# A change to a kernel

A Trainium2 kernel in raw Bass. Each change is traced through the code before it is run; then its result is given, and at the end why.

## The inputs

The reference program's inputs, by name, type and shape:

~~~text
x: float32 [3125, 96]
src: int32 [100000]
dst: int32 [100000]
edge_attr_16: float32 [100000, 16]
L0_gnn_bias1: float32 [96]
L0_gnn_bias2: float32 [96]
L0_gnn_gamma: float32 [96]
L0_gnn_beta: float32 [96]
L1_gnn_W_self1: float32 [96, 96]
L1_gnn_W_neigh1: float32 [96, 96]
L1_gnn_b1: float32 [96]
L1_gnn_W_self2: float32 [96, 96]
L1_gnn_W_neigh2: float32 [96, 96]
L1_gnn_b2: float32 [96]
L2_gnn_W1: float32 [96, 96]
L2_gnn_att_src1: float32 [96]
L2_gnn_att_dst1: float32 [96]
L2_gnn_b1: float32 [96]
L2_gnn_W2: float32 [96, 96]
L2_gnn_att_src2: float32 [96]
L2_gnn_att_dst2: float32 [96]
L2_gnn_b2: float32 [96]
L2_gnn_gn_weight: float32 [96]
L2_gnn_gn_bias: float32 [96]
L2_gnn_gn_mean_scale: float32 [96]
~~~

## The kernel

This version passes the check below. Parts that the changes do not touch are left out, as marked.

~~~python
from collections import namedtuple
from contextlib import ExitStack, contextmanager
import concourse.bass as bass
from concourse import mybir
F32, F16 = mybir.dt.float32, mybir.dt.float16
I32 = mybir.dt.int32
ALU = mybir.AluOpType
ACT = mybir.ActivationFunctionType
AX = mybir.AxisListType.X
P = 128
N = 3125
E = 100000
C = 96
NT = -(-N // P)
NP = NT * P
LAST = N - (NT - 1) * P
G = 5
NG = NT // G
# ... lines 19 to 39 left out
LOADS = (4, 8, 16, 24, 36, 36, 36, 36)
# ... lines 41 to 74 left out
def semaphores(nc, k, phase, names):
    held = namedtuple(phase, names)(*[nc.alloc_semaphore(f"{phase}_{n}") for n in names.split()])
# ... lines 77 to 88 left out
def centre_rows(nc, k, dve, g, centred):
    return dve.tensor_tensor(tiles(k.H, g), tiles(k.X, g), across(group(k.mean0, g)), ALU.subtract).then_inc(centred, 1)
# ... lines 91 to 103 left out
def build_adjacency(nc, k, d, c):
    def sb(name, shape, dt):
        return c.enter_context(nc.sbuf_tensor(name, shape, dt))
    def sem(name):
        k.held.append(nc.alloc_semaphore(name))
# ... lines 109 to 173 left out
    def _(sp):
        for part, array in zip((dst[0:EVEN, :], dst[EVEN:EP, :]), pieces(d.dst)):
            sp.dma_start(part, array).then_inc(dst_in, 16)
# ... lines 177 to 185 left out
        for part, array in zip((code_f[0:EVEN, :], code_f[EVEN:EP, :]), pieces(d.keys[1, LEAD:LEAD + E])):
            sp.dma_start(array, part).then_inc(keys_out, 16)
# ... lines 188 to 203 left out
    def _(pool):
# ... lines 205 to 218 left out
        pool.tensor_copy(k.ident_h[:, :], k.ident[:, :]).then_inc(idents, 1)
# ... lines 220 to 223 left out
    def _(dve):
# ... lines 225 to 269 left out
        def hot(load, q):
# ... lines 271 to 273 left out
            dve.tensor_tensor(hot_row[:, h, :, :].rearrange("p n (a b) -> p n a b", b=2),
# ... lines 275 to 277 left out
                              .to_broadcast([P, QUAD * WT, P // 2, 2]), ALU.is_equal).then_inc(hot_ready, 1)
            for b in range(WT - 1):
                at = first + b * QUAD
                dve.tensor_tensor(hot_codes(h, b).rearrange("p w (a b) -> p w a b", b=2),
# ... lines 282 to 284 left out
                                  .to_broadcast([P, QUAD, WIDE[b] // 2, 2]), ALU.is_equal).then_inc(hot_ready, 1)
# ... lines 286 to 354 left out
    def _(pe):
        n = NS // SLICES
        def keep_busy(times):
            for _ in range(times):
                nc.tensor.matmul(keys_ps[:, 0:NW], bound[:, 0:P], bound[:, :], start=True, stop=True)
# ... lines 360 to 369 left out
        def turn(load):
            rows = 2 * LOADS[load]
# ... lines 372 to 443 left out
    def _(act):
        for part, array in zip((src[0:EVEN, :], src[EVEN:EP, :]), pieces(d.src)):
            act.dma_start(part, array).then_inc(src_in, 16)
        act.preload_act_table(ACT.Copy)
        act.wait_ge(dst_in, 32)
        nc.scalar.activation(dst_scaled, dst, ACT.Copy, scale=HALF * NT).then_inc(scaled_ready, 1)
        act.wait_ge(rows_ready, 1)
        nc.scalar.activation(row_f, row_i, ACT.Copy).then_inc(rows_f_ready, 1)
        act.wait_ge(rows_f_ready, 1)
        for part, array in zip((row_f[0:EVEN, :], row_f[EVEN:EP, :]), pieces(d.keys[0, LEAD:LEAD + E])):
            act.dma_start(array, part).then_inc(keys_out, 16)
# ... lines 455 to 484 left out
        for p in range(PAIRS):
# ... lines 486 to 490 left out
            nc.scalar.activation(k.ADJ[:, :, 2 * p * W:2 * (p + 1) * W].rearrange("p t (b o) -> p t b o", o=W),
                                 counts_of(2 * (p % HELD), 2), ACT.Copy, scale=UNIT).then_inc(stored, 1)
# ... lines 493 to 498 left out
        with act.If(again):
            act.sem_inc(g_stored, 1)
            with act.Fori(0, NW) as w:
                act.wait_ge(g_window_done, w + 1)
                nc.scalar.activation(k.ADJ[:, :, bass.ds(w * W, W)].unsqueeze(2),
                                     counts_of(0, 1), ACT.Copy, scale=UNIT).then_inc(g_stored, 1)
# ... lines 505 to 511 left out
CHUNK = 4
CW = CHUNK * P
BC = C + 1
BIG = 3.0e38
BN_EPS = GN_EPS = 1e-5
def tiles(ap, g, n=G):
    return ap[:, g * n:(g + 1) * n, :] if isinstance(g, int) else ap[:, bass.ds(g * n, n), :]
# ... lines 519 to 524 left out
def part(y, q, g):
    return tiles(y, g)[:, :, q * C:(q + 1) * C]
def pe_aggregate(k, nc, pe, s, y, y_ready, reads, cols, after, drained=None, between=None, delayed=False):
# ... lines 528 to 553 left out
def keep_busy(nc, k, bank, times):
    for _ in range(times):
        nc.tensor.matmul(k.ps[:, bank, 0:P], k.ident_h[:, :], k.ident_h[:, :], start=True, stop=True)
def act_high(nc, k, g, high, y):
    nc.scalar.activation(part(y, 0, g), tiles(k.H, g), ACT.Copy, scale=SCALE).then_inc(high, 1)
def dve_low(nc, k, dve, g, high, y_ready, y):
    dve.wait_ge(high, g + 1)
# ... lines 561 to 570 left out
def row_variance(nc, k, dve, s, g):
    dve.wait_ge(s.row_moments, G * (g + 1))
    dve.tensor_scalar(group(k.row_dev, g), tiles(k.moments, g)[:, :, 1], LN_EPS, None, ALU.add).then_inc(s.variance, 1)
def row_scales(nc, k, dve, s, g):
    dve.wait_ge(s.deviation, g + 1)
    dve.reciprocal(group(k.row_scale, g), group(k.row_dev, g)).then_inc(s.row_scale, 1)
# ... lines 577 to 614 left out
def convolutions(nc, k, d, c, block):
    s = semaphores(nc, k, "c1", "chain vectors columns centred value high "
                   "y_ready summed emptied in_clipped in_root factor h_ready tiles_turned measured var_h dev_h affine gated back")
    u = semaphores(nc, k, "c2", "value high y_ready summed emptied added biased next_high next_y " + ROW_NAMES)
    w = semaphores(nc, k, "weights", "loads turned copied")
# ... lines 620 to 625 left out
    turned, logits = k.ps[0:C, 3, 256:256 + 2 * C], k.ps[0:C, 3, 256 + 2 * C:260 + 2 * C]
# ... lines 627 to 644 left out
    def _(dve):
# ... lines 646 to 656 left out
        def degrees(n, first, end):
            dve.wait_ge(s.emptied, 2 * end)
            chain(dve.tensor_scalar(k.in_deg[:, first:end], k.in_deg[:, first:end], 1.0, None, ALU.max))
            dve.reciprocal(k.inv_deg[:, first:end], k.in_deg[:, first:end]).then_inc(s.in_clipped, 1)
# ... lines 661 to 670 left out
        for j in range(NT):
# ... lines 672 to 674 left out
            add_parts(nc, k, tiles(k.H, j, 1), j % G).then_inc(s.emptied, 1)
# ... lines 676 to 692 left out
        dve.wait_ge(w.turned, 4)
        for n in range(2):
            dve.tensor_copy(k.att_weights[n][:, 0:C], turned[:, n * C:(n + 1) * C]).then_inc(w.copied, 1)
# ... lines 696 to 700 left out
        for g in range(NG):
            dve.wait_ge(s.back, g + 1)
            dve.tensor_tensor(tiles(k.H, g), back(g), across(group(k.out_norm, g)), ALU.mult).then_inc(u.value, 1)
# ... lines 704 to 712 left out
        for j in range(NT + 6):
            if j < NT:
                dve.wait_ge(u.summed, j + 1)
                add_parts(nc, k, tiles(k.H, j, 1), j % G).then_inc(u.emptied, 1)
# ... lines 717 to 735 left out
        for n, (first, end) in enumerate(zip((0, *FINISHED), FINISHED)):
# ... lines 737 to 763 left out
    def _(pe):
# ... lines 765 to 772 left out
        pe.wait_ge(s.high, 1)
# ... lines 774 to 779 left out
        for n in range(2):
            nc.tensor.transpose(turned[:, n * C:(n + 1) * C], w_in[:, n, :], k.ident[0:C, 0:C]).then_inc(w.turned, 1)
            nc.tensor.matmul(logits[:, 2 * n:2 * n + 2], w_in[:, n, :], a_in[:, n, :], start=True, stop=True).then_inc(w.turned, 1)
# ... lines 783 to 798 left out
def sage(nc, k, d, c, block):
# ... lines 800 to 807 left out
    HT = work(C, 4 * P)
    w_squares, HT = HT[:, 0:2 * C], HT.rearrange("p (a q) -> p a q", a=2)
    w1, w2 = (work(C, 2 * C) for n in range(2))
    b1, b2 = (work(P, C) for n in range(2))
    b1_column, parts, size = work(C, 1), work(C, 2), work(P, 4)
# ... lines 813 to 815 left out
    def _(sp):
# ... lines 817 to 822 left out
        for g in range(NG):
            sp.dma_start(d.kept_adj[g * G * P:(g + 1) * G * P, :].rearrange("(t p) q -> p t q", p=P), tiles(k.ADJ, g)).then_inc(u.adj_stored, 16)
        for g in range(NG):
            sp.wait_ge(u.normal, G * (g + 1))
            sp.dma_start(tiles(d.residual, g), tiles(k.H, g)).then_inc(u.stored, 16)
# ... lines 828 to 832 left out
    def _(dve):
# ... lines 834 to 836 left out
        chain(dve.tensor_reduce(parts[:, 0:1], w_squares, axis=AX, op=ALU.add))
        chain(dve.tensor_tensor(parts[:, 1:2], b1_column[:, :], b1_column[:, :], ALU.mult))
        nc.vector.scalar_tensor_tensor(out=parts[:, 0:1], in0=parts[:, 0:1], scalar=2.0 * C, in1=parts[:, 1:2],
                                       op0=ALU.mult, op1=ALU.add).then_inc(s.parts_ready, 1)
        def weights():
# ... lines 842 to 844 left out
            chain(dve.reciprocal(size[:, 2:3], size[:, 1:2]))
# ... lines 846 to 848 left out
        def mean_of(j, v):
            out = A[:, j % 3, :]
            dve.wait_ge(v.summed, j + 1)
            if j >= 3:
                dve.wait_ge(v.turned, j - 2)
# ... lines 854 to 856 left out
        def output_1(j):
            dve.wait_ge(s.product, j + 1)
            dve.tensor_tensor(k.H[:, j, :], k.ps[:, PRODUCT + j % 2, 0:C], b1[:, :], ALU.add).then_inc(s.added, 1)
        weights()
        for j in range(NT + 2):
# ... lines 862 to 865 left out
            if BIASED_FROM <= j < BIASED_FROM + NG:
# ... lines 867 to 869 left out
                dve.tensor_tensor(tiles(k.X, g), tiles(k.X, g), down(b2[:, :], G), ALU.add).then_inc(s.biased, 1)
            if j >= 2 * G and j % G == 0:
                dve_low(nc, k, dve, j // G - 2, s.high, u.y_ready, k.Y)
        dve_low(nc, k, dve, NG - 1, s.high, u.y_ready, k.Y)
# ... lines 874 to 891 left out
    def _(act):
        act.wait_ge(s.bound, 1)
        nc.scalar.activation(size[:, 1:2], size[:, 0:1], ACT.Sqrt).then_inc(s.bound_root, 1)
        def copy_turned(j, v):
            act.wait_ge(v.turned, j + 1)
            if j >= 2:
                act.wait_ge(v.product, j - 1)
            nc.scalar.activation(HT[:, j % 2, :], k.ps[0:C, TURNED, 0:2 * P], ACT.Copy).then_inc(v.copied, 1)
        def relu(g):
            act.wait_ge(s.added, G * (g + 1))
            nc.scalar.activation(tiles(k.H, g), tiles(k.H, g), ACT.Relu).then_inc(s.relu, 1)
            act.wait_ge(s.relu, g + 1)
            act_high(nc, k, g, s.high, k.Y)
# ... lines 905 to 918 left out
    def _(pe):
        def turn(j, v):
# ... lines 921 to 923 left out
            nc.tensor.transpose(k.ps[0:C, TURNED, 0:P], A[:, j % 3, :], k.ident[:, :])
            nc.tensor.transpose(k.ps[0:C, TURNED, P:2 * P], k.H[:, j, :], k.ident[:, :]).then_inc(v.turned, 1)
        def multiply(j, v, w):
# ... lines 927 to 930 left out
            nc.tensor.matmul(bank, HT[:, j % 2, 0:P], w[:, 0:C], start=True, stop=False)
            nc.tensor.matmul(bank, HT[:, j % 2, P:2 * P], w[:, C:2 * C], start=False, stop=True).then_inc(v.product, 1)
# ... lines 933 to 941 left out
        def bound(g):
            if g == NG - 2:
                pe.wait_ge(s.parts_ready, 1)
                nc.tensor.matmul(k.ps[:, PRODUCT, 0:1], k.ones[0:C, :], parts[:, 0:1], start=True,
                                 stop=True).then_inc(s.total_ready, 1)
        first, second = step(s, w1), step(u, w2)
# ... lines 948 to 952 left out
def load_destinations(k, d, sp, ch, done):
    sp.dma_start(k.spare[:, ch % 2 * G * P:(ch % 2 + 1) * G * P].rearrange("p (t q) -> p t q", q=P),
                 d.a_dst[ch * G:(ch + 1) * G, :].unsqueeze(0).to_broadcast([P, G, P])).then_inc(done, 16)
def prepare_attention(nc, k, d, c, block, name, layer):
    first = layer == 0
    s = semaphores(nc, k, name, "chain turned copied leaked product emptied_d emptied_a exp_ready t_ready high_ready low_ready "
                   "sized ad_turned ad_copied ad_stored row_0 row_1 extremes ex_turned ex_diag ex_rows looped diagonal_kept")
    weights = k.att_weights[layer]
    ext = k.ext
# ... lines 962 to 968 stand in the diff
    k.row_ready = s.row_0, s.row_1
    def largest(dve, g):
        source = tiles(k.Hg, g) if g < NG - 1 else products(g)
        if g < NG - 1:
# ... lines 973 to 975 left out
    def scaled(dve, g):
        dve.wait_ge(s.emptied_a, g + 1)
        dve.wait_ge(s.exp_ready, 2 * (g + 1))
        if g == 0 and first:
            dve.wait_ge(k.residual_stored, NG * 16)
        if g == 0 and first:
            dve.wait_ge(s.turned, 2)
        for a in range(2):
            if g:
                dve.wait_ge(s.low_ready, 2 * (g - 1) + a + 1)
            dve.tensor_tensor(scratch[a], tiles(k.Hg, g)[:, :, 0:BC], group(factors[a], g).unsqueeze(2).to_broadcast([P, G, BC]),
                              ALU.mult).then_inc(s.t_ready, 1)
    def low(dve, g):
        for a in range(2):
            dve.wait_ge(s.high_ready, 2 * g + a + 1)
            into = tiles(features[a], g)
            nc.vector.scalar_tensor_tensor(out=into[:, :, BC:2 * BC], in0=scratch[a], scalar=FEATURE_SCALE, in1=into[:, :, 0:BC],
                                           op0=ALU.mult, op1=ALU.subtract).then_inc(s.low_ready, 1)
    def high(act, g):
        if g == 0 and first:
            act.wait_ge(k.x_stored, 16)
        for a in range(2):
            act.wait_ge(s.t_ready, 2 * g + a + 1)
            nc.scalar.activation(tiles(features[a], g)[:, :, 0:BC], scratch[a], ACT.Copy, scale=FEATURE_SCALE).then_inc(s.high_ready, 1)
# ... lines 1000 to 1004 left out
    def _(sp):
        if first:
            sp.wait_ge(s.looped, 2)
            for from_tile, end, blocks in diagonal(k, 0, NT):
                sp.dma_start(d.kept_diagonal[:, from_tile:end, :], blocks).then_inc(s.diagonal_kept, 16)
# ... lines 1010 to 1019 stand in the diff
    @block.vector
    def _(dve):
        chain = Chain(dve, s.chain)
        def evict(g):
            dve.wait_ge(s.product, g + 1)
            dve.tensor_copy(group(k.a_d, g), products(g)[:, :, C + 1])
            dve.tensor_copy(group(k.a_s, g), products(g)[:, :, C]).then_inc(s.emptied_d, 1)
        chain(dve.memset(k.Hg[:, :, C:C + 1], 1.0))
        if first:
            dve.wait_ge(k.adj_stored, NG * 16)
            for from_tile, end, blocks in diagonal(k, 0, NT):
                dve.tensor_tensor(blocks, blocks, k.loops_h[:, :].unsqueeze(1).to_broadcast([P, end - from_tile, P]),
                                  ALU.add).then_inc(s.looped, 1)
        def leaky(g):
            dve.wait_ge(s.copied, g + 1)
            h = HT[g % len(HT)]
            nc.vector.scalar_tensor_tensor(out=h, in0=h, scalar=0.01, in1=h, op0=ALU.mult, op1=ALU.max).then_inc(s.leaked, 1)
        if not first:
            for g in range(len(HT)):
                leaky(g)
        for g in range(NG):
            evict(g)
            if 2 <= g < NG - 1:
                low(dve, g - 2)
            if 1 <= g < NG - 1:
                scaled(dve, g - 1)
# ... lines 1046 to 1049 left out
        dve.wait_ge(s.emptied_d, NG)
        chain.later(dve.tensor_scalar(k.s3[:, :], k.a_s[:, :], -1.0, None, ALU.mult))
        chain(dve.tensor_scalar(k.s2[:, :], k.a_d[:, :], -1.0, None, ALU.mult))
        chain.later(dve.tensor_tensor(k.s2[:, :], k.s2[:, :], k.a_d[:, :], ALU.max))
# ... lines 1054 to 1060 left out
        low(dve, NG - 3)
# ... lines 1062 to 1064 left out
        dve.tensor_scalar(ext[0:4, 5:9], k.ident[0:4, 0:4], ext[0:4, 4:5], None, ALU.mult).then_inc(s.ex_diag, 1)
        scaled(dve, NG - 2)
        dve.wait_ge(s.ex_rows, 1)
        chain.later(dve.tensor_copy(ext[:, 16:18], k.ps[:, 7, 0:2]))
# ... lines 1069 to 1082 stand in the diff
        if first:
            act.preload_act_table(ACT.Exp)
        def factor(g):
            act.wait_ge(s.emptied_d, g + 1)
            for a, scale in ((0, 1.0), (1, SLOPE)):
                nc.scalar.activation(group(factors[a], g), group(k.a_s, g), ACT.Exp, scale=scale).then_inc(s.exp_ready, 1)
        def empty(g):
            act.wait_ge(s.product, g + 1)
            nc.scalar.activation(tiles(k.Hg, g)[:, :, 0:C], products(g)[:, :, 0:C], ACT.Copy).then_inc(s.emptied_a, 1)
        def normalised(g, out, function, scale, shift):
            for t, a, z in turned_spans(g * G, (g + 1) * G):
# ... lines 1094 to 1099 stand in the diff
                normalised(g, HT[g], ACT.Identity, k.scale, k.shift).then_inc(s.copied, 1)
            act.preload_act_table(ACT.Exp)
        for g in range(NG):
            if first:
                act.wait_ge(s.turned, g + 1)
                if g >= 2:
                    act.wait_ge(s.product, g - 1)
                nc.scalar.activation(HT[g % 2], turned_banks(g), ACT.Copy).then_inc(s.copied, 1)
            elif g == 1:
                act.wait_ge(s.product, 1)
                normalised(NG - 1, HT[0], ACT.Identity, k.scale, k.shift).then_inc(s.copied, 1)
            if g >= 1:
                factor(g - 1)
# ... lines 1113 to 1123 stand in the diff
        def turn(g):
            pe.wait_ge(k.h_ready, G * (g + 1))
            if g >= 2:
                pe.wait_ge(s.copied, g - 1)
            for t in range(G):
                last = nc.tensor.transpose(turned_banks(g)[:, t * P:(t + 1) * P], k.H[:, g * G + t, :], k.ident[:, :])
            last.then_inc(s.turned, 1)
        def multiply(g):
            pe.wait_ge(s.copied if first else s.leaked, g + 1)
            if g >= 2:
                pe.wait_ge(s.emptied_d, g - 1)
                pe.wait_ge(s.emptied_a, g - 1)
            for t in range(G):
                last = nc.tensor.matmul(k.ps[:, 4 + g % 2, t * (C + 2):(t + 1) * (C + 2)], HT[g % len(HT)][:, t * P:(t + 1) * P],
                                        weights, start=True, stop=True)
            last.then_inc(s.product, 1)
        def busy_until(bank, *events):
            for event, count, times in events:
                pe.wait_ge(event, count)
                keep_busy(nc, k, bank, times)
        for g in range(NG + 1):
            if g < NG and first:
                turn(g)
            if g == 1 and first:
                busy_until(7, (k.x_added, NT, 14), (k.h_ready, NT - 4, 12), (k.h_ready, NT - 2, 12), (k.h_ready, NT, 12))
            if g >= 1:
# ... lines 1150 to 1160 stand in the diff
SLOPE = 0.2
NC = NT // CHUNK
SHIFT_STEPS, ROUND = 5, 6
CHUNKS, STRIDE = 8, 3
# ... lines 1165 to 1169 left out
STEEP = 1e30
BANKS, FIRST_BANK = 8, 4
AHEAD, BEHIND, BEHIND_LAST = 4, 4, 3
EARLY, LATE = (0, 1, 2), (0, 1)
# ... lines 1174 to 1179 stand in the diff
DRAINED = (6, 6, 8, 9, 11)
TURN_FROM, MEASURE_AT, MEASURED_EARLY = 10, (18, 22), 2
HELD_BACK = 4
def load_back(k, d, sp):
    for g in range(NG):
        sp.dma_start(tiles(k.R, g), tiles(d.residual, g)).then_inc(k.r_back, 16)
    for g in range(NG):
        sp.dma_start(tiles(k.X, g), tiles(d.kept_x, g)).then_inc(k.x_back, 16)
def diagonal(k, first, end):
# ... lines 1189 to 1191 left out
    return [(first, full, most)] + ([(full, NT, adj[:, full * (NP + P):NT * NP].unsqueeze(1))] if end == NT else [])
def reload_chunk(k, d, sp, m):
    for n, a in enumerate([m] + [a for a in range(NG) if a != m]):
# ... lines 1195 to 1198 left out
    for first, end, blocks in diagonal(k, m * G, (m + 1) * G):
# ... lines 1200 to 1202 left out
def turn_chunk(k, d, sp, m, first=0, end=NG):
# ... lines 1204 to 1206 left out
def attend(nc, k, d, name, b, last=False, passed=()):
    with ExitStack() as c:
        t = semaphores(nc, k, name, "chain exact_max over_ready under_ready used bank_done first_out both_out z_ready sum_ready "
                       "h_written row_0 row_1 exact_larger step_ready vectors tiles_turned measured")
        exact_names = "chain max_ready max_turned uv_ready diag_ready rows_ready exp_ready prob_ready used out_copied out_turned small h_written larger"
        s = namedtuple(name + "_exact", exact_names)(*t[0:len(exact_names.split())])
        own = c.enter_context(nc.sbuf_tensor(f"{name}_masks", [P, OWN * SLOT], F32))
# ... lines 1214 to 1216 left out
        vectors = c.enter_context(nc.sbuf_tensor(f"{name}_vectors", [P, 3 * CHUNK + G], F32))
        peak, u, v = (vectors[:, n * CHUNK:(n + 1) * CHUNK] for n in range(3))
        rz = vectors[:, 3 * CHUNK:]
        block = c.enter_context(nc.Block())
        diag = k.spare[:, 0:2 * CW].rearrange("p (a q) -> p a q", a=2)
# ... lines 1222 to 1225 left out
        def exact_vector(dve):
# ... lines 1227 to 1243 left out
            def shifts(ch, n):
                dve.wait_ge(s.max_turned, ch + 1)
                ad, pk, uu, vv = k.a_d[:, nodes(ch, n)], peak[:, 0:n], u[:, 0:n], v[:, 0:n]
# ... lines 1247 to 1270 left out
            def write(ch, n):
                dve.wait_ge(s.out_turned, ch + 1)
                sums = k.ps[:, TURN, 0:n * (C + 1)].rearrange("p (b q) -> p b q", q=C + 1)
                chain(dve.reciprocal(rz[:, 0:n], sums[:, :, C]))
                out = k.H[:, nodes(ch, n), :]
                dve.tensor_tensor(out, sums[:, :, 0:C], rz[:, 0:n].unsqueeze(2).to_broadcast([P, n, C]), ALU.mult).then_inc(s.h_written, 1)
# ... lines 1277 to 1287 left out
            chain(dve.reciprocal(ext[:, 5:6], k.unscale[:, 0:1]))
# ... lines 1289 to 1304 left out
        def exact_gpsimd(pool):
            for row_in in k.row_ready:
                pool.wait_ge(row_in, 16)
            def diagonals(ch, n):
                pool.wait_ge(s.uv_ready, ch + 1)
                for a, of in ((0, u), (1, v)):
                    pool.tensor_tensor(diag[:, a, 0:n * P].rearrange("p (b q) -> p b q", q=P),
                                       k.ident[:, :].unsqueeze(1).to_broadcast([P, n, P]),
                                       of[:, 0:n].unsqueeze(2).to_broadcast([P, n, P]), ALU.mult).then_inc(s.diag_ready, 1)
            with pool.Fori(0, CHUNKS) as ch:
                diagonals(ch, CHUNK)
        def exact_scalar(act):
            def exponentials(ch, n):
# ... lines 1318 to 1326 left out
                nc.scalar.activation(out_sb[0:C + 1, 0:n * P], k.ps[0:C + 1, OUT, 0:n * P], ACT.Copy).then_inc(s.out_copied, 1)
            with act.Fori(0, CHUNKS) as ch:
                exponentials(ch, CHUNK)
        def exact_tensor(pe):
            def turn_maxima(ch, n):
                pe.wait_ge(s.max_ready, ch + 1)
                for b in range(n):
                    last = nc.tensor.transpose(k.ps[:, TURN, b * P:(b + 1) * P], odd[:, b * P:(b + 1) * P], k.ident[:, :])
                last.then_inc(s.max_turned, 1)
            def rows(ch, n):
# ... lines 1337 to 1340 left out
            def turn_output(ch, n):
                pe.wait_ge(s.out_copied, ch + 1)
                for b in range(n):
                    last = nc.tensor.transpose(k.ps[:, TURN, b * (C + 1):(b + 1) * (C + 1)],
                                               out_sb[0:C + 1, b * P:(b + 1) * P], k.ident[0:C + 1, 0:C + 1])
# ... lines 1346 to 1351 left out
            def chunk(ch, n):
                turn_maxima(ch, n)
                rows(ch, n)
# ... lines 1355 to 1358 left out
            pe.wait_ge(s.h_written, CHUNKS)
# ... lines 1360 to 1362 left out
        dead, free_h = flat(k.Hg), flat(k.H[:, :, :])
        row = [k.spare[:, n * WIDTH:(n + 1) * WIDTH] for n in range(2)]
        parts = dead[:, SLOT:SLOT + G * 2 * BC].rearrange("p (t f) -> p t f", f=2 * BC)
        steps = NG * NT
        units = []
        for ch in range(NG):
            sizes = [1] * SINGLES[ch] + [MOST_TILES] * ((NT - SINGLES[ch]) // MOST_TILES)
            units += [(ch, sum(sizes[:n]), size) for n, size in enumerate(sizes)]
        unit_at = [u for u, (ch, first, n) in enumerate(units) for i in range(n)]
        def end_of(u):
            ch, first, n = units[u]
            return ch * NT + first + n
        def mask_slots():
            slots = [(own[:, SLOT * n:SLOT * (n + 1)], NG) for n in range(OWN)]
# ... lines 1377 to 1383 stand in the diff
                held_to[m] = end_of(u)
            return given
        over_slots = mask_slots()
        def step_of(x):
            at = (x - (end_of(unit_at[x]) - units[unit_at[x]][2])) * MASK
            return over_slots[unit_at[x]][0][:, at:at + MASK].bitcast(mybir.dt.bfloat16)
        def masks(u, dt):
            return over_slots[u][0][:, 0:units[u][2] * MASK].bitcast(dt).rearrange("p (n q) -> p n q", q=WIDTH)
        def over_of(x):
            return masks(unit_at[x], F16)[:, x - end_of(unit_at[x]) + units[unit_at[x]][2], :]
# ... lines 1394 to 1398 left out
        def counts_of(u):
            ch, first, n = units[u]
# ... lines 1401 to 1420 left out
        def small_vector(dve):
            def over(u):
                ch, first, n = units[u]
                dve.wait_ge(t.step_ready, end_of(u))
# ... lines 1425 to 1427 left out
            def under(u):
                dve.wait_ge(t.over_ready, u + 1)
                dve.tensor_tensor(counts_of(u), counts_of(u), masks(u, F16), ALU.subtract).then_inc(t.under_ready, 1)
            def add(ch, q):
# ... lines 1432 to 1443 stand in the diff
            for u, (ch, first, n) in enumerate(units):
                drains = [q for q in range(G) if ch and first <= DRAINED[q] < first + n]
                if drains:
                    under(u)
                    for q in drains:
                        add(ch - 1, q)
                if u + 1 < len(units):
# ... lines 1451 to 1458 stand in the diff
            measure(nc, k, dve, t.tiles_turned, t.measured, MEASURED_EARLY)
            for q in range(G):
                add(NG - 1, q)
            write(NG - 1)
# ... lines 1463 to 1477 stand in the diff
                j = ch * G + q
                if ch and q == 0:
                    act.wait_ge(t.h_written, ch)
                if q < G - 1:
                    act.wait_ge(t.bank_done, ch * (G - 1) + q + 1)
                else:
                    act.wait_ge(t.used, (ch + 1) * NT)
                nc.scalar.activation(parts[:, q, :], bank_of(j)[:, 0:2 * BC], ACT.Copy, scale=k.in_norm[:, j:j + 1]).then_inc(t.first_out, 1)
            for x in range(steps):
# ... lines 1487 to 1492 stand in the diff
            for q in range(G):
                first_out(NG - 1, q)
        def small_tensor(pe):
            def product(ch, i, q):
                j = ch * G + q
                x = ch * NT + i
                bank = bank_of(j)
                nc.tensor.matmul(bank[:, 0:2 * BC], over_of(x)[:, q * P:(q + 1) * P], features[0][:, i, :], start=i == 0, stop=False)
                return nc.tensor.matmul(bank[:, 2 * BC:4 * BC], under_of(x)[:, q * P:(q + 1) * P], features[1][:, i, :], start=False,
# ... lines 1502 to 1507 stand in the diff
                    j = ch * G + q
                    if i == 0 and j >= BANKS:
                        pe.wait_ge(t.both_out, j + 1 - BANKS)
                    end = product(ch, i, q)
                    if q == G - 1:
# ... lines 1513 to 1520 stand in the diff
                        use(ch, i, blocks)
                end = NT - (BEHIND if ch < NG - 1 else BEHIND_LAST)
                for i in range(AHEAD, end):
                    use(ch, i, range(G))
                    if ch == NG - 1 and i >= TURN_FROM:
                        if i == TURN_FROM:
                            pe.wait_ge(t.h_written, NG - 1)
# ... lines 1528 to 1531 left out
            for n in range(NC // 2, NC - 1):
                pe.wait_ge(t.both_out, (NG - 1) * G + n - NC // 2 + 1)
                turn_tiles(nc, k, pe, t.tiles_turned, n * CHUNK, (n + 1) * CHUNK)
            pe.wait_ge(t.h_written, NG)
            turn_tiles(nc, k, pe, t.tiles_turned, (NC - 1) * CHUNK, NT)
        @block.sync
        def _(sp):
# ... lines 1539 to 1541 left out
            with sp.If(wide):
                if last:
                    sp.wait_ge(s.h_written, CHUNKS)
# ... lines 1545 to 1549 left out
                        sp.sem_inc(k.adj_first, 16)
                        sp.sem_inc(k.adj_back[m], 16 * reloads(m))
            with sp.Else():
                small_sync(sp)
# ... lines 1554 to 1564 stand in the diff
        @block.gpsimd
        def _(pool):
            if passed:
                nc.clear_and_free_semaphores(passed)
            wide = pool.value_load(k.wide[0:1, 0:1], min_val=0, max_val=1)
# ... lines 1570 to 1578 stand in the diff
            with act.If(wide):
                exact_scalar(act)
            with act.Else():
                small_scalar(act)
        @block.tensor
        def _(pe):
# ... lines 1585 to 1587 left out
            with pe.Else():
                small_tensor(pe)
def graph_norm(nc, k, d, c, block, name):
# ... lines 1591 to 1594 left out
    def _(dve):
# ... lines 1596 to 1605 left out
        chain(dve.reciprocal(scale, dev))
# ... lines 1607 to 1616 left out
def last_norm(nc, k, d, c, block):
    s = semaphores(nc, k, "last", "scaled raised lifted bent added measured row_moments variance deviation row_scale row_factor row_shift "
                   "normal high y_ready unscaled summed emptied final stored")
    R = k.R
    held = flat(k.H[:, :, :])
    turned = [held[0:C, g * G * P:(g + 1) * G * P] for g in range(3)] + [k.spare[0:C, g * G * P:(g + 1) * G * P] for g in range(2)]
    row_stats = k.spare[:, 2 * G * P:2 * G * P + 6 * G].rearrange("p (t e) -> p t e", e=6)
# ... lines 1624 to 1630 left out
    def _(dve):
        def lift(g):
            dve.wait_ge(s.raised, g + 1)
            dve.wait_ge(k.r_back, 16 * NG)
            dve.tensor_tensor(flat(tiles(R, g)), raised(g), flat(tiles(R, g)), ALU.add).then_inc(s.lifted, 1)
        def bend(g):
            dve.wait_ge(s.lifted, g + 1)
            nc.vector.scalar_tensor_tensor(out=tiles(R, g), in0=tiles(R, g), scalar=LEAK, in1=tiles(R, g),
                                           op0=ALU.mult, op1=ALU.max).then_inc(s.bent, 1)
        def add(g):
            dve.wait_ge(s.bent, g + 1)
            dve.wait_ge(k.x_back, 16 * NG)
            dve.tensor_tensor(tiles(k.X, g), tiles(k.X, g), tiles(R, g), ALU.add).then_inc(s.added, 1)
# ... lines 1644 to 1654 left out
        def scales(g):
            dve.wait_ge(s.deviation, g + 1)
            dve.reciprocal(group(k.row_dev, g), group(k.row_dev, g)).then_inc(s.row_factor, 1)
# ... lines 1658 to 1660 left out
            nc.vector.scalar_tensor_tensor(out=group(k.row_shift, g), in0=tiles(k.moments, g)[:, :, 0], scalar=-1.0,
                                           in1=group(k.row_scale, g), op0=ALU.mult, op1=ALU.mult).then_inc(s.row_shift, 1)
        def low(g):
            dve.wait_ge(s.high, g + 1)
            nc.vector.scalar_tensor_tensor(out=part(k.Y, 1, g), in0=tiles(R, g), scalar=SCALE, in1=part(k.Y, 0, g), op0=ALU.mult,
                                           op1=ALU.subtract).then_inc(s.y_ready, 1)
# ... lines 1667 to 1671 left out
        for g in range(NG):
# ... lines 1673 to 1676 left out
            if g >= 1:
                low(g - 1)
# ... lines 1679 to 1683 left out
        low(NG - 1)
        dve.tensor_scalar(k.inv_deg[:, :], k.dis[:, :], 1 / (SCALE * UNIT), None, ALU.mult).then_inc(s.unscaled, 1)
        dve.wait_ge(s.unscaled, 1)
        def final(j):
            dve.wait_ge(s.emptied, j + 1)
            nc.vector.scalar_tensor_tensor(out=k.X[:, j, :], in0=k.H[:, j, :], scalar=k.inv_deg[:, j:j + 1], in1=k.X[:, j, :],
                                           op0=ALU.mult, op1=ALU.add).then_inc(s.final, 1)
        for j in range(NT):
            dve.wait_ge(s.summed, j // 2 + 1)
            nc.vector.tensor_reduce(tiles(k.H, j, 1), sums(j).rearrange("p (q f) -> p f q", q=PARTS), axis=AX,
# ... lines 1694 to 1698 left out
    def _(act):
        def scaled(g):
            for t, a, z in turned_spans(g * G, (g + 1) * G):
                last = nc.scalar.activation(turned[g][:, (t - g * G) * P:(t - g * G) * P + z - a], flat(k.ps[0:C, :, :])[:, a:z],
                                            ACT.Identity, scale=k.scale, bias=k.shift)
            last.then_inc(s.scaled, 1)
        def rows(g):
# ... lines 1706 to 1710 left out
            nc.scalar.activation(part(k.Y, 0, g), tiles(R, g), ACT.Copy, scale=SCALE).then_inc(s.high, 1)
        act.wait_ge(k.affine, 1)
        for g in range(NG):
            scaled(g)
        for g in range(NG):
            act_row_deviation(nc, k, act, s, g)
            rows(g)
    @block.tensor
    def _(pe):
        def keep_busy(at, times):
            for _ in range(times):
                nc.tensor.matmul(at, k.ident_h[:, :], k.ident_h[:, :], start=True, stop=True)
        def raise_rows(g):
            if g >= 4:
                pe.wait_ge(s.lifted, g - 3)
            pe.wait_ge(s.scaled, g + 1)
            for t in range(G):
                last = nc.tensor.transpose(raised(g)[:, t * C:(t + 1) * C], turned[g][:, t * P:(t + 1) * P], k.ident[0:C, 0:C])
# ... lines 1729 to 1751 left out
        pe.wait_ge(s.high, 1)
# ... lines 1753 to 1769 left out
        for first, end in zip((0, *ENDS), ENDS):
# ... lines 1771 to 1777 left out
def network(nc, d):
    with ExitStack() as c:
        def sb(name, shape, dt):
            return c.enter_context(nc.sbuf_tensor(name, shape, dt))
# ... lines 1782 to 1787 left out
        k.ident, k.ident_h, k.loops_h = sb("ident", [P, P], F32), sb("ident_h", [P, P], F16), sb("loops_h", [P, P], F16)
# ... lines 1789 to 1792 left out
        k.H = sb("h_sb", [P, NT, C], F32)
# ... lines 1794 to 1804 left out
        k.spare = y32[:, NT * (C + 2):]
# ... lines 1806 to 1812 left out
        k.s1, k.s2, k.s3, k.in_norm, k.in_deg, k.inv_deg, k.dis, k.a_s, k.a_s5, k.a_unit, k.a_d = (
            scalars[:, n, :] for n in range(11))
# ... lines 1815 to 1820 left out
        k.scaled = sb("scaled", [P, G * BC], F32)[:, :]
        k.att_weights_2 = sb("att_weights_2", [C, C + 2], F32)[:, :]
        k.ps = c.enter_context(nc.psum_tensor("banks", [P, 8, 512], F32))
# ... lines 1824 to 1851 left out
def program(nc, shapes):
    arrays = {short: nc.dram_tensor(f"in_{name}", shapes[name][0], shapes[name][1], kind="ExternalInput").ap()
              for name, short in INPUTS.items()}
    arrays["keys"] = nc.dram_tensor("edge_keys", [2, KEYS], F32).ap()
    arrays["residual"] = nc.dram_tensor("residual", [P, NT, C], F32).ap()
    arrays["a_dst"] = nc.dram_tensor("a_dst_rows", [NT, P], F32).ap()
    arrays["kept_adj"] = nc.dram_tensor("kept_adj", [NP, NP], F16).ap()
    arrays["kept_diagonal"] = nc.dram_tensor("kept_diagonal", [P, NT, P], F16).ap()
    arrays["kept_x"] = nc.dram_tensor("kept_x", [P, NT, C], F32).ap()
    arrays["out"] = nc.dram_tensor("out_x", [N, C], F32, kind="ExternalOutput").ap()
# ... lines 1862 to 1872 left out
~~~

## The check

Each version is built for the chip and then run in the instruction-level simulator with its race detector on. The run must end, and the outputs must be finite and agree with the reference within bounds. A version can fail by a data race, a semaphore race, a deadlock, NaN or inf, wrong values, a read of memory that it has not written, or a refusal by the build. The simulator fills memory that was never written with NaN and refuses most reads of bytes that still belong to an earlier tile. The race detector takes semaphore waits and drains, with what follows from them, as order. Queue order serves between TensorE's matmuls and transposes, except in the row-tile case below; on another engine it does not order a compute instruction's write after an earlier compute instruction's read, whatever the distance. It also counts as data races, when nothing orders them, two engines on one PSUM bank and 32-partition quadrant, reads included; two matmuls from different row tiles of one tiling mode into one bank and quadrant; and two Pool instructions in which different Q7 cores both read or both write the same 16 partitions, the cores being counted from each operand's start partition. A wait on an engine's compute instruction covers its earlier compute instructions. Most reads of SBUF or PSUM bytes last written under another tensor's name are refused, padding included.

## Change 1, to the kernel above

~~~diff
--- before.py
+++ after.py
@@ -962,7 +962,9 @@
     size = c.enter_context(nc.sbuf_tensor(f"{name}_size", [P, NG], F32))
     scratch = [k.scaled, flat(k.H[:, :, :])[:, 0:G * BC]]
     scratch = [a.rearrange("p (t f) -> p t f", f=BC) for a in scratch]
-    HT = [k.spare[0:C, a * G * P:(a + 1) * G * P] for a in range(2)]
+    turned = c.enter_context(nc.sbuf_tensor(f"{name}_turned", [C, 2, G * P], F32))
+    HT = [turned[:, a, :] for a in range(2)]
+    destinations = [c.enter_context(nc.sbuf_tensor(f"{name}_rows{n}", [rows, P], F32)) for n, rows in enumerate((2 * G, NT - 2 * G))]
     if not first:
         HT += [flat(k.H[0:C, :, :])[:, G * BC + a * G * P:G * BC + (a + 1) * G * P] for a in range(2)]
     factors, features = (k.s1, k.a_unit), (k.G1, k.G2)
@@ -1010,10 +1012,13 @@
         else:
             reload_chunk(k, d, sp, NG - 1)
         sp.wait_ge(s.ad_copied, 1)
-        sp.dma_start(d.a_dst, HT[0][0:NT, 0:P]).then_inc(s.ad_stored, 16)
+        sp.dma_start(d.a_dst[0:2 * G, :], destinations[0][:, :]).then_inc(s.ad_stored, 16)
         sp.wait_ge(s.ad_stored, 16)
         for ch in range(2):
             load_destinations(k, d, sp, ch, k.row_ready[ch])
+        sp.wait_ge(s.ad_copied, 2)
+        sp.dma_start(d.a_dst[2 * G:NT, :], destinations[1][:, :]).then_inc(s.ad_stored, 16)
+        sp.wait_ge(s.ad_stored, 32)
         if first:
             sp.wait_ge(k.residual_stored, NG * 16)
             sp.wait_ge(s.diagonal_kept, 2 * 16)
@@ -1069,14 +1074,7 @@
         chain.later(dve.tensor_scalar(ext[0:1, 9:10], k.ps[0:1, 7, 3:4], SMALL / LARGEST * SMALLEST, BIG, ALU.is_lt, ALU.mult))
         chain(dve.tensor_reduce(ext[0:1, 0:1], k.ps[0:1, 7, 0:4], axis=AX, op=ALU.max))
         chain(dve.tensor_scalar(k.wide[0:1, 0:1], ext[0:1, 0:1], ext[0:1, 9:10], SMALL, ALU.max, ALU.is_gt))
-    def last_features(dve):
-        low(dve, NG - 2)
-        scaled(dve, NG - 1)
-        low(dve, NG - 1)
-    def last_highs(act):
-        high(act, NG - 2)
-        high(act, NG - 1)
-    k.last_features, k.last_highs, k.low_ready = last_features, last_highs, s.low_ready
+    k.low_of, k.scale_of, k.high_of, k.low_ready = low, scaled, high, s.low_ready
     k.late = s.emptied_a, s.exp_ready, s.t_ready, s.high_ready, s.low_ready
     @block.scalar
     def _(act):
@@ -1094,6 +1092,10 @@
                 last = nc.scalar.activation(out[:, (t - g * G) * P:(t - g * G) * P + z - a], flat(k.ps[0:C, :, :])[:, a:z],
                                             function, scale=scale, bias=shift)
             return last
+        def copy_rows(part):
+            act.wait_ge(s.ad_turned, part + 1)
+            rows = destinations[part]
+            nc.scalar.activation(rows[:, :], k.ps[0:rows.shape[0], (6, 2)[part], 0:P], ACT.Copy).then_inc(s.ad_copied, 1)
         if not first:
             act.wait_ge(k.affine, 1)
             for g in range(len(HT)):
@@ -1113,11 +1115,12 @@
                 empty(g - 1)
             if g >= 2:
                 high(act, g - 2)
-        act.wait_ge(s.ad_turned, 1)
-        nc.scalar.activation(HT[0][0:NT, 0:P], k.ps[0:NT, 2, 0:P], ACT.Copy).then_inc(s.ad_copied, 1)
+            if g == NG - 1:
+                copy_rows(0)
         act.wait_ge(s.sized, NG)
         empty(NG - 1)
         factor(NG - 1)
+        copy_rows(1)
         nc.scalar.activation(k.in_norm[:, :], k.a_d[:, :], ACT.Exp, scale=1 - SLOPE).then_inc(s.exp_ready, 1)
     @block.tensor
     def _(pe):
@@ -1150,11 +1153,15 @@
                 multiply(g - 1)
                 if first:
                     keep_busy(nc, k, 7, 6)
+            if g == 3:
+                pe.wait_ge(s.emptied_d, 2)
+                nc.tensor.transpose(k.ps[0:2 * G, 6, 0:P], k.a_d[:, 0:2 * G], k.ident[:, :]).then_inc(s.ad_turned, 1)
         if first:
             busy_until(7, (s.copied, NG, 12))
         pe.wait_ge(s.emptied_d, NG)
-        nc.tensor.transpose(k.ps[0:NT, 2, 0:P], k.a_d[:, :], k.ident[:, :]).then_inc(s.ad_turned, 1)
+        nc.tensor.transpose(k.ps[0:NT - 2 * G, 2, 0:P], k.a_d[:, 2 * G:NT], k.ident[:, :]).then_inc(s.ad_turned, 1)
         pe.wait_ge(s.extremes, 1)
+        pe.wait_ge(s.ad_copied, 1)
         nc.tensor.transpose(k.ps[0:4, 6, 0:P], ext[:, 0:4], k.ident[:, :]).then_inc(s.ex_turned, 1)
         pe.wait_ge(s.ex_diag, 1)
         nc.tensor.matmul(k.ps[:, 7, 0:4], k.ones[0:4, :], ext[0:4, 5:9], start=True, stop=True).then_inc(s.ex_rows, 1)
@@ -1174,6 +1181,8 @@
 OWN, UNBRANCHED = 4, 2
 MOST_TILES = 3
 SINGLES = (4, 1, 1, 1, 1)
+SUMMED_AFTER = 8
+HIGH_AFTER, LOW_AFTER, SCALED_AFTER, SCALED_UNTIL = (3, 12), (4, 7), 5, 22
 MASK = G * P // 2
 SLOT = MOST_TILES * MASK
 DMA_SCRATCH = 1024
@@ -1377,7 +1386,7 @@
             slots += [(dead[:, 0:SLOT], NG)]
             for at in range(NT * C - SLOT, -1, -SLOT):
                 slots.append((free_h[:, at:at + SLOT], at // (G * C) + 1))
-            given, held_to = [], [0] * len(slots)
+            given, held_to = [], [0] * (len(slots) - 1) + [SCALED_UNTIL]
             for u in range(len(units)):
                 m = min((m for m in range(len(slots)) if units[u][0] < slots[m][1]), key=lambda m: held_to[m])
                 given.append((slots[m][0], held_to[m]))
@@ -1432,12 +1441,16 @@
                 j = ch * G + q
                 dve.wait_ge(t.first_out, j + 1)
                 dve.tensor_tensor(parts[:, q, :], parts[:, q, :], bank_of(j)[:, 2 * BC:4 * BC], ALU.add).then_inc(t.both_out, 1)
+            def invert(ch):
+                if ch:
+                    dve.wait_ge(t.h_written, ch)
+                dve.wait_ge(t.sum_ready, ch + 1)
+                dve.reciprocal(rz[:, 0:G], parts[:, :, C]).then_inc(t.z_ready, 1)
             def write(ch):
                 out = tiles(k.H, ch)
                 dve.wait_ge(t.both_out, (ch + 1) * G)
                 dve.tensor_tensor(parts[:, :, 0:BC], parts[:, :, 0:BC], parts[:, :, BC:2 * BC], ALU.add).then_inc(t.sum_ready, 1)
-                dve.wait_ge(t.sum_ready, ch + 1)
-                dve.reciprocal(rz[:, 0:G], parts[:, :, C]).then_inc(t.z_ready, 1)
+                invert(ch)
                 dve.wait_ge(t.z_ready, ch + 1)
                 dve.tensor_tensor(out, parts[:, :, 0:C], rz[:, 0:G].unsqueeze(2).to_broadcast([P, G, C]), ALU.mult).then_inc(t.h_written, 1)
             over(0)
@@ -1451,8 +1464,16 @@
                     over(u + 1)
                 if not drains:
                     under(u)
-                if ch and first <= DRAINED[G - 1] + 1 < first + n:
+                if ch == NG - 1 and first <= DRAINED[G - 1] + 1 < first + n:
                     write(ch - 1)
+                if 0 < ch < NG - 1 and first <= DRAINED[G - 1] + SUMMED_AFTER < first + n:
+                    invert(ch - 1)
+                if u == LOW_AFTER[0]:
+                    k.low_of(dve, NG - 2)
+                if u == SCALED_AFTER:
+                    k.scale_of(dve, NG - 1)
+                if u == LOW_AFTER[1]:
+                    k.low_of(dve, NG - 1)
                 for at in MEASURE_AT:
                     if ch == NG - 1 and first <= at < first + n:
                         measure(nc, k, dve, t.tiles_turned, t.measured, MEASURE_AT.index(at))
@@ -1463,15 +1484,22 @@
             for n in range(MEASURED_EARLY + 1, NC + 1):
                 measure(nc, k, dve, t.tiles_turned, t.measured, n)
             dve.wait_ge(t.h_written, NG)
+        def small_gpsimd(pool):
+            for ch in range(NG - 2):
+                pool.wait_ge(t.both_out, (ch + 1) * G)
+                pool.tensor_tensor(parts[:, :, 0:BC], parts[:, :, 0:BC], parts[:, :, BC:2 * BC], ALU.add).then_inc(t.sum_ready, 1)
+                pool.wait_ge(t.z_ready, ch + 1)
+                pool.tensor_tensor(tiles(k.H, ch), parts[:, :, 0:C], rz[:, 0:G].unsqueeze(2).to_broadcast([P, G, C]),
+                                   ALU.mult).then_inc(t.h_written, 1)
         def step(act, x):
             ch, i = divmod(x, NT)
+            if x == SCALED_UNTIL:
+                act.wait_ge(k.low_ready, 2 * NG)
             if i == 0:
                 act.wait_ge(k.row_ready[ch] if ch < 2 else (t.row_0, t.row_1)[ch % 2], 16 * max(ch // 2, 1))
             u = unit_at[x]
             if over_slots[u][1] and x == end_of(u) - units[u][2]:
                 act.wait_ge(t.used, over_slots[u][1])
-            elif u >= OWN and x == end_of(u) - units[u][2]:
-                act.wait_ge(k.low_ready, 2 * NG)
             nc.scalar.activation(step_of(x), row[ch % 2], ACT.Relu, bias=k.a_s5[:, i:i + 1], scale=STEEP).then_inc(t.step_ready, 1)
         def small_scalar(act):
             def first_out(ch, q):
@@ -1487,6 +1515,8 @@
                 ch, i = divmod(x, NT)
                 if x >= UNBRANCHED:
                     step(act, x)
+                if x in HIGH_AFTER:
+                    k.high_of(act, NG - 2 + HIGH_AFTER.index(x))
                 for q in range(G):
                     if ch and DRAINED[q] == i:
                         first_out(ch - 1, q)
@@ -1502,6 +1532,8 @@
                                         stop=i == NT - 1)
             def use(ch, i, blocks):
                 u = unit_at[ch * NT + i]
+                if ch == 0 and i % G == 0:
+                    pe.wait_ge(k.low_ready, 2 * (i // G + 1))
                 pe.wait_ge(t.over_ready, u + 1)
                 pe.wait_ge(t.under_ready, u + 1)
                 for q in blocks:
@@ -1513,8 +1545,7 @@
                         end.then_inc(t.used, 1)
                     elif i == NT - 1:
                         end.then_inc(t.bank_done, 1)
-            keep_busy(nc, k, 1, 32)
-            pe.wait_ge(k.low_ready, 2 * NG)
+            keep_busy(nc, k, 1, 6)
             for ch in range(NG):
                 for blocks in (EARLY, range(len(EARLY), G)):
                     for i in range(AHEAD):
@@ -1554,11 +1585,9 @@
             sp.wait_ge(t.vectors, 4 * 16)
         @block.vector
         def _(dve):
-            k.last_features(dve)
             wide = dve.value_load(k.wide[0:1, 0:1], min_val=0, max_val=1)
             with dve.If(wide):
                 dve.wait_ge(t.step_ready, UNBRANCHED)
-                dve.wait_ge(k.low_ready, 2 * NG)
                 exact_vector(dve)
             with dve.Else():
                 small_vector(dve)
@@ -1570,9 +1599,10 @@
             with pool.If(wide):
                 pool.wait_ge(t.step_ready, UNBRANCHED)
                 exact_gpsimd(pool)
+            with pool.Else():
+                small_gpsimd(pool)
         @block.scalar
         def _(act):
-            k.last_highs(act)
             for x in range(UNBRANCHED):
                 step(act, x)
             wide = act.value_load(k.wide[0:1, 0:1], min_val=0, max_val=1)
~~~

### Trace

1. Hunks in order.
 - HT[0], HT[1] leave `k.spare` for a new `turned` [C, 2, 640]; two `destinations` tensors, [10, 128] and [15, 128].
 - SP stores `d.a_dst` in two parts (`ad_copied` 1 and 2, `ad_stored` 16 and 32) and loads rows 0 and 1 into `k.spare` between them.
 - `last_features` and `last_highs` become `k.low_of`, `k.scale_of`, `k.high_of`.
 - Act gains `copy_rows` (banks 6 and 2); PE splits the transpose of `k.a_d`.
 - The last mask slot is held until 22; write splits into `invert` (DVE) and `small_gpsimd` (Pool), over `parts`, `rz`, `k.H`.
 - step, `small_scalar` and `use` get new waits on `low_ready`; the pre-branch calls disappear.

2. New tensors. `turned` is written by Act under its own name (`nc.scalar.activation(HT[g % 2], turned_banks(g), ...)` or `normalised`) before PE or DVE read it. The `destinations` are written whole by `copy_rows`: 10 and 15 rows of 128. Growth per partition is 5120 + 512 + 512 = 6144 bytes. No total can be formed, since most allocations are left out. The 15360-byte masks belong to `attend`'s own stack, so they need not be live at the same time.

3. Does the split transpose read finished data? At g = 3 PE does `pe.wait_ge(s.emptied_d, 2)`; evict(0) and evict(1) fill `a_d` columns 0..9, and the increment sits on the later a_s copy, so the a_d copy is covered. The second part waits `emptied_d` NG = 5. Output rows are 10 and 15, matching `destinations`.

4. Is bank 6 free at g = 3? In the first layer, `busy_until` at g = 1 has waited `(k.h_ready, NT, 12)`, so the layer before has produced all its tiles. In the second layer the old turned tiles may lie there. With FIRST_BANK 4 the final chunk's j = 20..24 take banks 0..4 if `bank_of` wraps from there, which puts tiles 4..7 in bank 6: groups 0 and 1. emptied_d 2 follows product 2, leaked 2, copied 2, so Act has read those groups. Later `pe.wait_ge(s.ad_copied, 1)` keeps `ex_turned` off bank 6 until `copy_rows(0)` has read it. Bank 2 waits for all five evictions.

5. Can the row copy block Act? `copy_rows(0)` stands at g = 4 after `high(act, 2)`; `ad_turned` 1 needs only PE at g = 3, which needs evict(1). `copy_rows(1)` follows empty(4) and factor(4), while PE's second transpose needs evict(4) only. No cycle appears.

6. Is `k.spare` overwritten while in use? The row DMAs start after ad_copied 1 and `ad_stored` 16. HT no longer lies there, and ad_copied follows PE's earlier reads through `ad_turned`. Rows read are ch 0 and 1, a_dst 0..9, exactly the stored part. The second store is issued only after the first reached 16, so 32 means both; SP itself waits 32 before later row loads. This also respects the Trainium skill's DMA page, on which two DMAs are not ordered by sharing a queue and the full semaphore count is what shows that data has landed.

7. Slots by hand. MASK 320, SLOT 960. Slots: own0..3, dead (Hg 0..960), H 1440..2400, H 480..1440. Units of ch 0: four singles, then 4-6, 7-9, 10-12, 13-15, 16-18, 19-21, 22-24. u0..3 take own0..3; u4 dead; u5 H 1440; u6..u9 own0..3 (held 1, 2, 3, 4); u10 dead (7); u11 H 1440 (10); u12..u15 own (13, 16, 19, 22); u16 takes the last slot (22).

8. The old `low_ready` wait at u >= OWN is gone. Does a mask overwrite data of the late features? scratch[1] is H 0..485 and touches only the last slot, 480..1440. That slot is first used at u16, x = 38, after Act's `if x == SCALED_UNTIL` waited low_ready 10. `scaled(4)` reads Hg group 4, from column 1940 or above; dead ends at 960 and `parts` at 1930. Groups 0 and 1 of Hg were read by scaled(0) and scaled(1), ahead of the t_ready that `high(act, 2)` waited for.

9. Deadlock among DVE, Act and PE in ch 0?
 - `high_of(3)` after step 3 needs t_ready 8, from scaled(3) in the preparation.
 - DVE u = 4 runs over(5), needing step 9, then low(3).
 - u = 5 runs over(6), needing step 12. Act issues step 12 before `high_of(4)`, so over(6) passes; scaled(4) then gives t_ready 10.
 - u = 7 needs step 18 for over(8). Slots own0..2 need used 1..3, which PE gives from tiles 0..2 with low_ready 2 only.
 - low(4) then brings low_ready to 10; Act's x = 22 and PE's i = 20 pass.

10. Are features complete when PE reads them? use waits `2 * (i // G + 1)` at i = 0, 5, 10, 15, 20: values 2, 4, 6, 8, 10, each covering low and, through its `high_ready` wait, high of that group. `scaled(4)` overwrites scratch after low_ready 7 and 8, so DVE's reads in low(3) and Act's in high(3) are finished.

11. Pool's sum and product. Operands are SBUF only, which suits the Trainium skill's PSUM page: GpSimd cannot touch PSUM. For ch 0: both_out 5, sum in place, sum_ready 1; DVE's invert(0) at ch 1, unit 19-21, waits it, writes rz, z_ready 1; Pool multiplies into H 0..480, h_written 1. The z_ready wait also orders Pool's second instruction after its own first. Both start at partition 0, so the cores match.

12. Reuse. `first_out(1, 0)` at ch 2, i = 6 waits h_written 1, so `parts` is free. invert(1) waits h_written 1 before rewriting rz. ch runs 0..2 on Pool and DVE takes 3 and 4. DVE's sum_ready 4 follows both_out 20, whose first_out(3, 0) waited h_written 3; h_written 4 follows `dve.wait_ge(t.h_written, ch)` with 3. So increments from two engines never compete for one threshold. Pool's H group 1 (480..960) follows both_out 10, after every ch 1 use of the last slot.

13. The wide branch no longer finishes features 3 and 4. The exact code shown waits none of those counts; DVE reaches its branch through `value_load` of `k.wide`, computed after scaled(3). What exact lines read from features is left out.

14. Weighing: no printed line gives a race or cycle. The riskiest new access is the last slot over scratch[1] columns 480..485, closed by `act.wait_ge(k.low_ready, 2 * NG)` at x = 22. Remaining doubt is SBUF space and unseen lines. The forecast is a pass.

Verdict before the run: it passes the check (chance of passing: 77 in 100).

### Result

The version passed the check.

## Why change 1 passed

A near version failed with a data race:

~~~text
PsumBankConflict: PSUM bank conflict (core 0): PE WRITE(banks) and the earlier Activation READ(banks) both use PSUM bank 6, partitions 0-31, and nothing orders them: the earlier instruction is Activation instruction #532 and engine PE is only synchronized with Activation instructions through #529.
Prior Instruction I-9817 : ACT Activation wait:S[prep1_ad_turned]>=1 out=[dt.float32@prep1_rows0_set:[[128, 10], [1, 128]]] in=[dt.float32@banks_set+3072:[[4096, 10], [1, 128]], 0, 1, 0] func=ActivationFunctionType.Copy  update:S[prep1_ad_copied]++1
[cut]
~~~

From that version to this one:

~~~diff
--- before.py
+++ after.py
@@ -1162,4 +1162,5 @@
         nc.tensor.transpose(k.ps[0:NT - 2 * G, 2, 0:P], k.a_d[:, 2 * G:NT], k.ident[:, :]).then_inc(s.ad_turned, 1)
         pe.wait_ge(s.extremes, 1)
+        pe.wait_ge(s.ad_copied, 1)
         nc.tensor.transpose(k.ps[0:4, 6, 0:P], ext[:, 0:4], k.ident[:, :]).then_inc(s.ex_turned, 1)
         pe.wait_ge(s.ex_diag, 1)
~~~

The easiest place to break is PSUM bank 6 in the preparation. `copy_rows(0)` reads `k.ps[0:rows.shape[0], (6, 2)[part], 0:P]`: ten partitions of bank 6, on Act. Later PE runs `nc.tensor.transpose(k.ps[0:4, 6, 0:P], ext[:, 0:4], k.ident[:, :])`, four partitions of the same bank and quadrant. The waits on `emptied_d` and `extremes` do not cover that Act read. The added `pe.wait_ge(s.ad_copied, 1)` does, because `copy_rows(0)` makes the first `ad_copied` increment.

The near version lacks only this line. Its message gives the prior read as Act instruction #532, which waits for `prep1_ad_turned`, reads ten rows at `banks_set+3072` and updates `prep1_ad_copied`. PE was ordered only through Act #529. The message cuts off the PE instruction; the `ext` transpose directly after the missing wait is the likely one. If each activation counts one, #529 is `empty(3)`, with the two of `high(act, 2)` between it and the copy (an inference).

The deciding rule is the check's: two engines on one bank and 32-partition quadrant must be ordered, reads included. The Trainium skill's PSUM page states the same hazard and says that the hardware raises an error instead of stalling. The near version on a chip: not run.

The trace in hindsight. The forecast was right. Step 4 decided it: it named `pe.wait_ge(s.ad_copied, 1)` as what keeps the `ext` transpose off bank 6, and the near version's race confirms that.

Step 5 is false in "needs only PE at g = 3, which needs evict(1)": `multiply(2)` precedes that transpose in the same trip and also waits `leaked` or `copied` 3 and `emptied_a` 1. Those come earlier, so no cycle results. Step 1 is false where it lists `small_scalar` among the places with new waits on `low_ready`: the diff adds only `k.high_of(...)` there, which waits `t_ready`. Step 9 uses the right count.

Step 4's placement of tiles 4..7 in bank 6 and step 13's exact branch rested on left-out lines. The pass settles the space doubt and the bank order on the simulated run; whether the exact branch ran is not shown.

To carry over. When a change gives a PSUM bank a new reader on another engine, find the next write to that bank and 32-partition quadrant and check that its engine waits for a count that the reader itself increments or that follows it. A wait on an earlier instruction of the reader's engine, or on a third engine that has not waited for the read, is not enough.
